# A change to a kernel

A Trainium2 kernel in raw Bass. Each change is traced through the code before it is run; then its result is given, and at the end why.

## The inputs

From the reference program:

~~~python
kernel_name = 'mk_gnn_resnorm_d2_gnn_r8_7d9b43'
_drawn_inputs = setup_inputs
def setup_inputs(seed: int=0):
    np.random.seed(seed)
    _w = jnp.asarray
    def _rec_inputs():
        import jax
        import jax.numpy as jnp
        _gk = jax.random.key(seed)
        x = 0.0001712 + 1 * jax.random.normal(jax.random.fold_in(_gk, 1), (12500, 16), jnp.float32)
        src = jax.random.randint(jax.random.fold_in(_gk, 2), (400000,), 0, 12500, jnp.int32)
        dst = jax.random.randint(jax.random.fold_in(_gk, 3), (400000,), 0, 12500, jnp.int32)
        _o = jnp.argsort(dst, stable=True)
        src = src[_o]
        dst = dst[_o]
        return (x, src, dst)
    x, src, dst = _rec_inputs()
    def _L0_gnn_setup():
        import jax, jax.numpy as jnp
        import numpy as np
        STALK_DIM = 16
        N_NODES = 6250
        N_EDGES = 50000
        HIDDEN = 64
        key = jax.random.key(seed)
        k1, k2, k3, k4 = jax.random.split(key, 4)
        d = STALK_DIM
        x = jax.random.normal(k1, (N_NODES, d), dtype=jnp.float32)
        edge_index = jax.random.randint(k2, (2, N_EDGES), 0, N_NODES, dtype=jnp.int64)
        W1 = jax.random.normal(k3, (HIDDEN, 2 * d), dtype=jnp.float32) * (1.0 / np.sqrt(2 * d))
        b1 = jnp.zeros((HIDDEN,), dtype=jnp.float32)
        W2 = jax.random.normal(k4, (d, HIDDEN), dtype=jnp.float32) * (1.0 / np.sqrt(HIDDEN))
        b2 = jnp.zeros((d,), dtype=jnp.float32)
        return {'x': x, 'edge_index': edge_index, 'W1': W1, 'b1': b1, 'W2': W2, 'b2': b2}
    _L0_gnn_all = _L0_gnn_setup()
    _L0_gnn_in = {k: v for k, v in _L0_gnn_all.items() if k in ('W1', 'b1', 'W2', 'b2')}
    del _L0_gnn_all
    def _L1_gnn_setup():
        import jax, jax.numpy as jnp
        import numpy as np
        key = jax.random.key(seed)
        k1, k2, k3, k4 = jax.random.split(key, 4)
        N, E, D = (12500, 400000, 16)
        x = jax.random.normal(k1, (N, D), dtype=jnp.float32)
        edge_index = jax.random.randint(k2, (2, E), 0, N, dtype=jnp.int64)
        s = 1.0 / np.sqrt(D)
        W1 = jax.random.normal(k3, (D, 16), dtype=jnp.float32) * s
        b1 = jnp.zeros((16,), dtype=jnp.float32)
        W2 = jax.random.normal(k4, (16, 16), dtype=jnp.float32) * s
        b2 = jnp.zeros((16,), dtype=jnp.float32)
        return {'x': x, 'edge_index': edge_index, 'W1': W1, 'b1': b1, 'W2': W2, 'b2': b2}
    _L1_gnn_all = _L1_gnn_setup()
    _L1_gnn_in = {k: v for k, v in _L1_gnn_all.items() if k in ('W1', 'b1', 'W2', 'b2')}
    del _L1_gnn_all
    return {'x': x, 'src': src, 'dst': dst, 'L0_gnn_W1': _L0_gnn_in['W1'], 'L0_gnn_b1': _L0_gnn_in['b1'], 'L0_gnn_W2': _L0_gnn_in['W2'], 'L0_gnn_b2': _L0_gnn_in['b2'], 'L1_gnn_W1': _L1_gnn_in['W1'], 'L1_gnn_b1': _L1_gnn_in['b1'], 'L1_gnn_W2': _L1_gnn_in['W2'], 'L1_gnn_b2': _L1_gnn_in['b2']}
def setup_inputs(seed=0):
    import zlib
    import numpy as np
    out = dict(_drawn_inputs(seed))
    spreads = {'L0_gnn_b1': (0.0, 0.8),
     'L0_gnn_b2': (0.0, 0.53),
     'L1_gnn_b1': (0.0, 0.1),
     'L1_gnn_b2': (0.0, 0.1)}
    factors = {}
    for name, (base, spread) in spreads.items():
        noise = np.random.default_rng([zlib.crc32(name.encode()), seed]).standard_normal(out[name].shape)
        drawn = base * np.exp(spread * noise) if base else spread * noise
        out[name] = jnp.asarray(drawn.astype(out[name].dtype))
    for name, factor in factors.items():
        out[name] = (out[name] * factor).astype(out[name].dtype)
    return out
~~~

## The kernel

This version passes the check below. Parts that the changes do not touch are left out, as marked.

~~~python
import math
import numpy as np
import concourse.bass as bass
import concourse.mybir as mybir
from contextlib import ExitStack
def ceil_div(a, b):
    return -(-a // b)
def gnn_kernel(nc, x, src, dst, mlp_w1, mlp_b1, mlp_w2, mlp_b2, gcn_w1, gcn_b1, gcn_w2, gcn_b2, out):
    F32, I32, BF16, U8 = mybir.dt.float32, mybir.dt.int32, mybir.dt.bfloat16, mybir.dt.uint8
    ALU, ACT, AX = mybir.AluOpType, mybir.ActivationFunctionType, mybir.AxisListType
    P = 128
    N, D = x.shape
# ... lines 13 to 16 left out
    NW = NB // 2
# ... lines 18 to 22 left out
    BANK = 512
# ... lines 24 to 26 left out
    CH = 8
    CPR = WID // CH
# ... lines 29 to 31 left out
    NST = 488
    assert NST * P >= (E + (CH - 1) * ROWS) // CH + ROWS * (NW - 1) + (P - 1) * NW
    LW = 512
    NONE = LW * P
    ZERO = NST * P
    FAR = 1 << 20
    BAD = (1 << 22) - 1
    G = NST // 2
# ... lines 40 to 44 left out
    HALF = NB // 2
# ... lines 46 to 53 left out
    XW = 3 * D
    RW = 3 * D + 2
    ctx = ExitStack()
    with ctx:
        ctx.enter_context(nc.allow_non_contiguous_dma(reason="small transposed weights"))
        def sb(name, shape, dt=F32, of=None):
            return (of or ctx).enter_context(nc.sbuf_tensor(name, shape, dt))
        def sem(name):
            return ctx.enter_context(nc.semaphore(name))
        def dram(name, shape, dt=F32):
            return nc.dram_tensor(name, shape, dt, kind="Internal").ap()
        dst_samples = dram("dst_samples", [P, BLOCKS])
        dst_blocks = dram("dst_blocks", [P * BLOCKS, BLOCK])
        key_rows = dram("key_rows", [EP, P])
        chunk_keys = dram("chunk_keys", [P * CPR, CH])
        dst_wide = dram("dst_wide", [P, WID], BF16)
        xd_rows = dram("xd_rows", [P * CPR, CH * XW])
        src_list = dram("src_list", [NONE, 1])
        dst_list = dram("dst_list", [NONE, 1])
# ... lines 73 to 79 stand in the diff
        before = sb("before", [P, P])
        first = sb("first", [P, P])
# ... lines 82 to 98 left out
        src_idx = sb("src_idx", [P, LW], I32)
        dst_idx = sb("dst_idx", [P, LW], I32)
# ... lines 101 to 141 left out
        pb = ExitStack()
# ... lines 143 to 165 left out
        seg_idx = sb("seg_idx", [P, COLS], I32, of=pb)
# ... lines 167 to 170 left out
        tots = sb("tots", [P, 2, NW], of=pb)
        sts_i = sb("sts_i", [P, 2, NW], I32, of=pb)
        sts = sb("sts", [P, 2, NW + 1], of=pb)
        sts_end = sb("sts_end", [P, 2, NW + 1], of=pb)
        lead = sb("lead", [P, 2, NW + 1], of=pb)
        cums = sb("cums", [P, NW], of=pb)
        shift = sb("shift", [P, 1], of=pb)
        at_src = sb("at_src", [P, NW], of=pb)
# ... lines 179 to 185 stand in the diff
        pad_c = sb("pad_c", [P, 1], of=pb)
        put_pad = sb("put_pad", [P, 1], I32, of=pb)
        val_pad = sb("val_pad", [P, 1], of=pb)
        lists = sb("lists", [P, 2, LW], of=pb)
        list_keep = sb("list_keep", [P, 2, LW], of=pb)
# ... lines 191 to 222 left out
        xs_buf = [sb(f"xs_buf{k}", [P, 2, CH, XW], of=pe_) for k in range(4)]
# ... lines 224 to 234 left out
        whole = [sb(f"whole{k}", [P, 2 * CH, 2, D], of=pe_) for k in range(2)]
# ... lines 236 to 240 left out
        msg_out = [sb(f"msg_out{k}", [P, 2, 2 * CH, RW], BF16, of=pe_) for k in range(2)]
        rel_st = [sb(f"rel_st{k}", [P, 2 * CH, 2], BF16, of=pe_) for k in range(2)]
        pe_.close()
        pf = ExitStack()
        ctx.enter_context(pf)
        got = [sb(f"got{k}", [P, 2, CH * RW], BF16, of=pf) for k in range(4)]
        lane_hot2 = [sb(f"lane_hotb{k}", [P, 2 * CH, 2 * P], BF16, of=pf) for k in range(2)]
        rel_neg2 = sb("rel_negb", [P, FAR_TILES2], of=pf)
        apart2 = sb("apartb", [P, FAR_TILES2, 2 * P], BF16, of=pf)
# ... lines 250 to 256 stand in the diff
        agg = sb("agg", [P, NB, D], of=pf)
        tmp = sb("tmp", [P, NB, D], of=pf)
        node_xt = sb("node_xt", [P, NG * P], of=pf)
        pf.close()
        ps = ctx.enter_context(nc.psum_tensor("ps", [P, 8 * BANK], F32))
# ... lines 262 to 282 left out
        ps_val = [ps[:, k * BANK:k * BANK + CH * 3 * D].rearrange("p (t c) -> p t c", c=3 * D) for k in range(4)]
# ... lines 284 to 301 left out
        list_zeroed, lists_cleared, none_cleared = sem("list_zeroed"), sem("lists_cleared"), sem("none_cleared")
# ... lines 303 to 319 left out
        xd_got = [sem(f"xd_got{k}") for k in range(4)]
# ... lines 321 to 326 left out
        lhot_ready, msgs_ready, group_done = sem("lhot_ready"), sem("msgs_ready"), sem("group_done")
        msgs_cleared, rest_ready, rel_copied, pieces_copied = sem("msgs_cleared"), sem("rest_ready"), sem("rel_copied"), sem("pieces_copied")
        pacc_ready, acc_added = sem("pacc_ready"), sem("acc_added")
        msg_stored = [sem(f"msg_stored{k}") for k in range(2)]
        got_rows = [sem(f"got_rows{k}") for k in range(4)]
        lhot2_ready = [sem(f"lhot2_ready{l}") for l in range(3)]
        pacc2_ready = [sem(f"pacc2_ready{l}") for l in range(3)]
# ... lines 334 to 338 left out
        val_copied = [sem(f"val_copied{l}") for l in range(2)]
        val_stored = [[sem(f"val_stored{l}_{k}") for k in range(2)] for l in range(2)]
        parts_ready = [sem(f"parts_ready{l}") for l in range(3)]
        nt_in, nt_ready, nt_copied, nh_ready = sem("nt_in"), sem("nt_ready"), sem("nt_copied"), sem("nh_ready")
        key_copied = sem("key_copied")
        xs_used = sem("xs_used")
# ... lines 345 to 357 left out
        flat = "a b -> (a b)"
        key_v = key_rows.rearrange(flat).rearrange("(p t) -> p t", p=P)
        dst_wide_v = dst_wide.rearrange(flat)
# ... lines 361 to 367 stand in the diff
        N_WEIGHTS = 3 * 4 + 2 + 2 + 2 + 2 + 2 * PER
        MARKS = 2 * NW + 1
        LAST = G // 4 - 1
        p3_done = sem("p3_done")
# ... lines 372 to 374 left out
        def _(sp):
# ... lines 376 to 383 left out
            sp.wait_ge(keys_ready, 1)
            sp.dma_start(key_v, key_f[:, :]).then_inc(keys_stored, 16)
# ... lines 386 to 394 stand in the diff
            sp.dma_start(dst_wide, dst_perm[:, :, :].rearrange("p j e -> p (j e)")).then_inc(sorted_stored, 16)
            sp.wait_ge(marks_put, 16 * MARKS)
            for l, of in enumerate((src_list, dst_list)):
# ... lines 398 to 400 left out
            def load_wide(row, e):
                sp.dma_start(dw_in[e][:, :], dst_wide_v[bass.ds(row * WID, WID)].partition_broadcast(P)).then_inc(dw_got[e], 16)
            def store_row(i, e):
                sp.wait_ge(rowx_copied, i * 2 + (e + 1))
                sp.dma_start(xd_v[:, bass.ds(i * 2 + e, 1), :],
# ... lines 406 to 408 left out
            with sp.Fori(0, P // 2 - 1) as i:
# ... lines 410 to 417 left out
            sp.wait_ge(turn_copied, 2)
            sp.dma_start(turn8_v, turned_8[:, :, :]).then_inc(wide_stored, 16)
# ... lines 420 to 459 stand in the diff
            sp.wait_ge(out_stored, 32)
        @block.gpsimd
        def _(pool):
# ... lines 463 to 486 left out
            def gather(into, table, index):
                return pool.indirect_dma_start(out=into, out_offset=None, in_=table,
                                               in_offset=bass.IndirectOffsetOnAxis(index, 0))
            pool.wait_ge(blocks_stored, 32)
            for s in range(PROBES):
                pool.wait_ge(probe_ready, s + 1)
                for h in range(HALF):
                    at = s % 2 * HALF + h
                    gather(found[:, h, :], dst_samples if s < 2 else dst_blocks, probe_i[:, at:at + 1]).then_inc(found_got, 16)
# ... lines 496 to 499 left out
            for c in range(COLS):
                gather(keys[0][:, c * P:(c + 1) * P], key_rows, seg_idx[:, c:c + 1]).then_inc(seg_got, 16)
            def mark(into, at, value):
                pool.indirect_dma_start(out=into, out_offset=bass.IndirectOffsetOnAxis(at, 0), in_=value, in_offset=None,
                                        bounds_check=NONE - 1, oob_is_err=False).then_inc(marks_put, 16)
            pool.wait_ge(lists_cleared, 32)
# ... lines 506 to 512 stand in the diff
            for s in range(NST):
                if s % 4 == 0:
                    pool.wait_ge(rowx_copied, 2 + s // 4)
                gather(src_key[:, s * CH:(s + 1) * CH], chunk_keys, src_idx[:, s:s + 1]).then_inc(keys_got, 16)
# ... lines 517 to 546 stand in the diff
            w1_t = mlp_w1.rearrange("o f -> f o")
            w2_t = mlp_w2.rearrange("o f -> f o")
# ... lines 549 to 570 left out
            with act.Fori(0, GROUPS // 2) as i:
# ... lines 572 to 574 left out
            def root(n):
                act.wait_ge(sqrt_in, n)
# ... lines 577 to 582 stand in the diff
                at = act.value_load(row_at[0:1, bass.ds(row, 1)], min_val=0, max_val=NW * 12 * D)
                act.activation(row_tab[e][:, :], parts[:, bass.ds(at, 12 * D)], ACT.Copy).then_inc(rtab_ready, 1)
            def copy_row(i, e, more=True, warm=True):
# ... lines 586 to 588 left out
                if warm:
                    act.wait_ge(xd_stored[e], i * 16)
                for c in range(0, COLS, 16):
                    d = min(c + 16, COLS)
                    last = act.activation(xd_out[e][:, c:d, 0:2 * D], ps_row[e][:, c:d, :], ACT.Copy)
# ... lines 594 to 613 left out
            def tables(i, q):
                for h in range(2):
                    at = act.value_load(wide_at[0:1, 0, bass.ds(i * 8 + (2 * q + h), 1)], min_val=0, max_val=NW * 12 * D)
                    last = act.activation(wide_tab[q % 2][:, h, :], parts[:, bass.ds(at, 12 * D)], ACT.Copy)
                last.then_inc(wtab_ready, 1)
            def put_x(i, q):
                s = q % 4
                act.wait_ge(px_ready, i * 4 + (q + 1))
                act.wait_ge(xd_got[s], i * 32 + (32 * (q // 4) + 32))
# ... lines 623 to 625 left out
                act.activation(pair[:, :, :, D:2 * D], xs_buf[s][:, :, :, 0:D], ACT.Copy).then_inc(x_ready, 1)
            def copy_rel(i, q):
# ... lines 628 to 630 left out
                act.activation(rel_st[q % 2][:, :, :], rel.unsqueeze(2).to_broadcast([P, 2 * CH, 2]), ACT.Copy).then_inc(rel_copied, 1)
            def far_hots(i, q):
                act.activation(rel_neg[:, :], src_rel[:, bass.ds(i * (8 * CH) + (2 * CH * q + NEAR), FAR_TILES)], ACT.Copy,
# ... lines 634 to 645 left out
            def copy_pieces(i, q):
                s = q % 2
# ... lines 648 to 654 stand in the diff
                for c, of in enumerate((whole[s], low[s])):
                    last = act.activation(msg_out[s][:, :, :, c * D:(c + 1) * D].rearrange("p s t c -> p t s c"), top_half(of), ACT.Copy)
                last.then_inc(pieces_copied, 1)
            def turn(i, q, ahead=2):
# ... lines 659 to 661 left out
                act.activation(xt[:, :], ps_t, ACT.Copy).then_inc(xt_copied, 1)
# ... lines 663 to 671 left out
                for h in range(2):
                    at = slice(h * 2 * P, (h + 1) * 2 * P)
# ... lines 674 to 680 left out
                if later(i, q, 2):
                    act.wait_ge(xs_used, i * 4 + (q - 1))
# ... lines 683 to 699 left out
            far_hots(LAST, 3)
            for q in (2, 3):
                copy_pieces(LAST, q)
            def far_hots2(l, i, q):
                act.activation(rel_neg2[:, :], dst_key[:, bass.ds(i * (8 * CH) + (2 * CH * q + NEAR2), FAR_TILES2), 0], ACT.Copy,
                               scale=-1.0).then_inc(neg2_ready, 1)
                act.wait_ge(neg2_ready, i * 4 + (l * G + q + 1))
                if l > 0 or later(i, q, 1):
                    act.wait_ge(far2_ready, i * 4 + (l * G + q))
# ... lines 709 to 711 left out
                act.wait_ge(apart2_ready, i * 4 + (l * G + q + 1))
                if later(i, q, 2):
                    act.wait_ge(pacc2_ready[l], i * 8 + (2 * q - 2))
# ... lines 715 to 721 stand in the diff
                               ACT.Copy).then_inc(key_copied, 1)
            act.wait_ge(pacc_ready, G)
            for q in range(4):
                copy_keys(0, q)
                act.wait_ge(key_copied, q + 1)
                far_hots2(0, 0, q)
            with act.Fori(1, G // 4) as i:
                for q in range(4):
                    copy_keys(i, q)
                    act.wait_ge(key_copied, i * 4 + (q + 1))
                    far_hots2(0, i, q)
            root(3)
            for l in range(2):
                act.wait_ge(nt_ready, l + 1)
                for c in range(0, NG * P, BANK):
                    e = min(c + BANK, NG * P)
                    last = act.activation(node_xt[:, c:e], ps_nt[:, c:e], ACT.Copy)
                last.then_inc(nt_copied, 1)
                act.wait_ge(parts_ready[l + 1], 1)
                def tables2(i, q):
                    for h in range(2):
                        at = act.value_load(wide_at[0:1, 1, bass.ds(i * 8 + (2 * q + h), 1)], min_val=0, max_val=NW * 6 * D)
                        last = act.activation(wide_tab2[q % 2][:, h, :], parts[:, bass.ds(at, 6 * D)], ACT.Copy)
                    last.then_inc(wtab2_ready[l], 1)
                def copy_vals(i, q, ahead=True, warm=True):
                    for h in range(2):
                        act.wait_ge(pval_ready[l], i * 8 + (2 * q + h + 1))
# ... lines 749 to 756 stand in the diff
                    copy_vals(0, q, warm=q >= 2)
                with act.Fori(1, LAST) as i:
                    for q in range(4):
                        copy_vals(i, q)
                for q in range(4):
                    copy_vals(LAST, q, ahead=q < 2)
                for q in range(4):
                    far_hots2(l + 1, 0, q)
                with act.Fori(1, G // 4) as i:
# ... lines 766 to 771 left out
        def _(pe):
# ... lines 773 to 822 left out
            def expand_row(i, e, warm=True):
# ... lines 824 to 827 left out
                for t in range(COLS):
                    for half in range(2):
                        for part in range(3):
                            at = (half * 3 + part) * 2 * D
# ... lines 832 to 848 left out
            def expand(i, q):
# ... lines 850 to 852 left out
                for h in range(2):
                    for t in range(CH):
                        for half in range(2):
                            for part in range(3):
                                at = (half * 3 + part) * 2 * D
# ... lines 858 to 861 left out
            def collect(i, q):
                s = q % 2
                pe.wait_ge(msgs_ready, i * 4 + (q + 1))
                pe.wait_ge(pieces_copied, i * 4 + (q + 1))
# ... lines 866 to 876 left out
            def turn(i, q, ahead=True):
# ... lines 878 to 886 left out
                for c in range(4):
                    rows = slice(c * 2 * D, (c + 1) * 2 * D)
# ... lines 889 to 897 left out
                for h in range(2):
                    pe.wait_ge(hid_ready, i * 8 + (2 * q + h + 1))
                    for t in range(CH):
                        at = (2 * h + t // 4) * P
                        last = mm(ps_v[:, h * CH + t, :], hid[:, t % 4, at:at + P], w2c[:, :], start=False, stop=h == 1 and t == CH - 1)
# ... lines 903 to 906 left out
            with pe.Fori(1, LAST) as i:
                for q in range(4):
                    turn(i, q)
            for q in range(4):
                turn(LAST, q, ahead=q < 3)
            for q in range(1, 4):
                collect(LAST, q)
# ... lines 914 to 920 stand in the diff
                        if warm:
# ... lines 922 to 928 stand in the diff
                        last.then_inc(pacc2_ready[l], 1)
                for q in range(4):
                    add_group(0, q, warm=q >= 2)
                with pe.Fori(1, G // 4) as i:
# ... lines 933 to 935 left out
            for l in (1, 2):
# ... lines 937 to 946 left out
                def expand_vals(i, q, warm=True):
# ... lines 948 to 950 left out
                    for h in range(2):
                        if warm:
                            pe.wait_ge(val_copied[l - 1], i * 8 + (2 * q + h - 3))
# ... lines 954 to 966 left out
        def _(dve):
# ... lines 968 to 970 left out
            def step(ins):
                done[0] += 1
                ins.then_inc(dve_done, 1)
                dve.wait_ge(dve_done, base[0] + done[0])
# ... lines 975 to 1002 left out
            def one_hots(e, col):
# ... lines 1004 to 1008 left out
                v.tensor_tensor(hot_hi[e][:, :, :], hi.to_broadcast([P, NB, T]), iota_lo[:, 0:NB, :], ALU.is_equal).then_inc(hot_ready, 1)
# ... lines 1010 to 1130 left out
            v.memset(list_keep[:, :, :], 0.0).then_inc(list_zeroed, 1)
# ... lines 1132 to 1143 left out
            at = 0
            p = 1
            while p < WID:
# ... lines 1147 to 1155 left out
                for n, k in enumerate(level):
# ... lines 1157 to 1194 left out
                    at = 1 - at
# ... lines 1196 to 1227 left out
            step(v.tensor_copy(sts[:, :, 0:NW], sts_i[:, :, :]))
            for l in range(2):
                last = v.tensor_tensor_scan(sts_end[:, l, 0:NW], ones[:, 0:NW], sts[:, l, 0:NW], 0.0, ALU.mult, ALU.add)
            step(last)
            v.tensor_copy(lead[:, :, NW:NW + 1], sts_end[:, :, NW - 1:NW])
            step(v.tensor_tensor(lead[:, :, 0:NW], sts_end[:, :, 0:NW], sts[:, :, 0:NW], ALU.subtract))
            step(v.tensor_scalar(lead[:, :, :], lead[:, :, :], float(P), None, ALU.mult))
            v.tensor_tensor(at_src[:, :], ps_fore[:, 0:NW], lead[:, 0, 0:NW], ALU.add)
            step(v.tensor_tensor_scan(small[0][:, 0:NW], ones[:, 0:NW], tots[:, 1, :], 0.0, ALU.mult, ALU.add))
            step(v.tensor_tensor(small[0][:, 0:NW], small[0][:, 0:NW], tots[:, 1, :], ALU.subtract))
            step(v.tensor_tensor(small[0][:, 0:NW], lead[:, 1, 0:NW], small[0][:, 0:NW], ALU.subtract))
            step(v.tensor_tensor(small[0][:, 0:NW], small[0][:, 0:NW], row_hot[:, :], ALU.mult))
            step(v.tensor_reduce(shift[:, :], small[0][:, 0:NW], AX.X, ALU.add))
# ... lines 1241 to 1256 stand in the diff
            v.tensor_tensor(put_pad[:, :], pad_c[:, :], small[2][:, 0:1], ALU.add)
            v.memset(val_pad[:, :], float(ZERO + 1)).then_inc(marks_ready, 1)
# ... lines 1259 to 1261 left out
            for c in range(LW // P):
                last = v.tensor_scalar(iota_w[:, c * P:(c + 1) * P], iota_f[:, :], float(c * P), None, ALU.add)
            step(last)
            for l in range(2):
# ... lines 1266 to 1271 stand in the diff
            for l in range(2):
                last = v.tensor_tensor_scan(list_val[:, l, :], list_keep[:, l, :], lists[:, l, :], 0.0, ALU.mult, ALU.add)
# ... lines 1274 to 1284 left out
            for l in range(2):
                last = v.tensor_tensor_scan(list_val[:, l, :], list_keep[:, l, :], lists[:, l, :], carry_c[:, l:l + 1], ALU.mult, ALU.add)
# ... lines 1287 to 1289 left out
            v.tensor_scalar(wide_at[0:1, 0, :], ps_wide[0][0:1, :], float(12 * D), None, ALU.mult)
            v.tensor_scalar(wide_at[0:1, 1, :], ps_wide[0][0:1, :], float(6 * D), None, ALU.mult)
            step(v.tensor_scalar(wide_at[0:1, 2, :], ps_wide[1][0:1, :], float(6 * D), None, ALU.mult))
            dve.wait_ge(vals_turned, 1)
            for l, (to, top) in enumerate(((src_idx, P * CPR - 1), (dst_idx, ZERO + P - 1))):
                last = v.tensor_scalar(to[:, :].rearrange("p (r c) -> p c r", c=LW // P),
                                       ps_list[l].rearrange("p (c r) -> p c r", r=P), -1.0, float(top), ALU.add, ALU.min)
# ... lines 1297 to 1303 stand in the diff
            v.memset(xd_out[1][:, :, :], 0.0).then_inc(xd_cleared, 1)
            def row_hots(i, e, warm=True):
                dve.wait_ge(dw_got[e], i * 16 + 16)
                if warm:
                    dve.wait_ge(rowx_ready, i * 2 + (e - 1))
                for half in range(2):
                    last = v.tensor_scalar(dst_hot[e][:, half, :], dw_in[e][:, :], slot_id[:, half:half + 1], None, ALU.is_equal)
                last.then_inc(dhot_ready, 1)
            for e in range(2):
                row_hots(0, e, warm=False)
            with dve.Fori(1, P // 2) as i:
# ... lines 1315 to 1320 left out
            dve.wait_ge(keys_got, 16 * NST)
# ... lines 1322 to 1329 left out
            v.tensor_tensor(src_rel[:, 0:n].rearrange("p (s c) -> p s c", c=CH), half_i[:, :].rearrange("p (s c) -> p s c", c=CH),
                            wide_base[:, 0:NST].unsqueeze(2).to_broadcast([P, NST, CH]), ALU.subtract).then_inc(rel_ready, 1)
# ... lines 1332 to 1352 left out
            def acc_at(i, q, h, kind):
                return dve.value_load(wide_at[0:1, kind, bass.ds(i * 8 + (2 * q + h), 1)], min_val=0, max_val=NW * 6 * D)
# ... lines 1355 to 1360 left out
            def lane_hots(i, q, piece):
                s, at = q % 2, slice(piece * 4, min(piece * 4 + 4, NEAR))
# ... lines 1363 to 1373 left out
            def turn(i, q, ahead=True, begins=True):
# ... lines 1375 to 1388 left out
                if sums:
                    at = [acc_at(i, q - 3, h, 1) for h in range(2)]
# ... lines 1391 to 1398 left out
                if ends:
                    dve.wait_ge(xs_used, i * 4 + q)
# ... lines 1401 to 1430 left out
                if ends:
                    need(b4)
                    if later(i, q, 3):
                        dve.wait_ge(pieces_copied, i * 4 + (q - 2))
                    v.tensor_tensor(whole[p][:, :, :, :], mb, pb_, ALU.subtract).then_inc(group_done, 1)
                    lane_hots(i, q - 1, 1)
                if begins:
                    need(a7)
                    v.tensor_tensor(mirr[s][:, :, ::-1, :], xw, pa_, ALU.subtract).then_inc(xs_used, 1)
                if ends:
                    dve.wait_ge(group_done, i * 4 + q)
                    v.tensor_tensor(low[p][:, :, :, :], whole[p][:, :, :, :], top_half(whole[p]), ALU.subtract).then_inc(rest_ready, 1)
# ... lines 1443 to 1449 stand in the diff
                last = v.memset(msg_out[k][:, :, :, :], 0.0)
            last.then_inc(msgs_cleared, 1)
# ... lines 1452 to 1459 left out
            with dve.Fori(1, LAST) as i:
# ... lines 1461 to 1464 left out
            base[0], done[0] = 0, begun + (LAST - 1) * LINKS * 4
            for q in range(4):
                turn(LAST, q, ahead=q < 2)
            turn(LAST, 4, ahead=False, begins=False)
            for q in range(2, 4):
                dve.wait_ge(pacc_ready, LAST * 4 + (q + 1))
                for h in range(2):
# ... lines 1472 to 1481 stand in the diff
                    if l == 0:
                        dve.wait_ge(key_copied, i * 4 + (q + 1))
                    if warm > 1:
                        dve.wait_ge(pacc2_ready[l], i * 8 + (2 * q - 2))
                    cuts = [0, 5, 9, NEAR2]
                    if warm > 0:
                        at = [acc_at(i, q - 1, h, 2) for h in range(2)]
                    for k in range(3):
                        t = slice(cuts[k], cuts[k + 1])
                        last = lanes(lane_hot2[s][:, t, :], rel[:, t, :], t.stop - t.start)
                        if k < 2 and warm > 0:
                            dve.wait_ge(pacc2_ready[l], i * 8 + (2 * q + k - 1))
                            add_at(i, q - 1, k, at[k], ps_sum[(q - 1) % 2 * 2 + k], acc2_added[l])
                    last.then_inc(lhot2_ready[l], 1)
                for q in range(4):
                    turn(0, q, warm=q)
                with dve.Fori(1, G // 4) as i:
                    for q in range(4):
                        turn(i, q)
                for h in range(2):
                    dve.wait_ge(pacc2_ready[l], LAST * 8 + (7 + h))
                    add_sums(LAST, 3, h, ps_sum[2 + h], acc2_added[l], 2)
                dve.wait_ge(acc2_added[l], 2 * G)
# ... lines 1505 to 1518 left out
            step(v.tensor_reduce(agg[:, :, :], acc_v, AX.X, ALU.add))
            step(v.tensor_tensor(agg[:, :, :], agg[:, :, :], per_node(dis), ALU.mult))
# ... lines 1521 to 1526 stand in the diff
            for l in (1, 2):
                step(v.memset(acc[:, :], 0.0))
# ... lines 1529 to 1532 left out
                def expand_hots(i, q, warm=True):
                    dve.wait_ge(sw2_got[l - 1][q], i * 16 + 16)
                    if warm:
                        dve.wait_ge(pval_ready[l - 1], i * 8 + (2 * q - 2))
                    for half in range(2):
                        last = v.tensor_scalar(wide_hot2[q % 2][:, half, :], sw_in2[q][:, :], slot_id[:, half:half + 1], None, ALU.is_equal)
# ... lines 1539 to 1544 left out
                dve.wait_ge(pval_ready[l - 1], 2 * G)
                dve.wait_ge(val_copied[l - 1], 2 * G)
# ... lines 1547 to 1574 left out
~~~

## The check

Each version is built for the chip and then run in the instruction-level simulator with its race detector on. The run must end, and the outputs must be finite and agree with the reference within bounds. A version can fail by a data race, a semaphore race, a deadlock, NaN or inf, wrong values, a read of memory that it has not written, or a refusal by the build. The simulator fills memory that was never written with NaN and refuses most reads of bytes that still belong to an earlier tile.

## Change 1, to the kernel above

~~~diff
--- before.py
+++ after.py
@@ -73,7 +73,6 @@
         src_wide = dram("src_wide", [LW, CH * P], BF16)
         src_byte = dram("src_byte", [LW, CH * P], U8)
         msg_rows = dram("msg_rows", [ZERO + P, CH * RW], BF16)
-        val_rows = dram("val_rows", [ZERO + P, CH * 3 * D], BF16)
         ident = sb("ident", [P, P])
         ident_b = sb("ident_b", [P, P], BF16)
         ones = sb("ones", [P, P])
@@ -179,7 +178,6 @@
         at_dst = sb("at_dst", [P, NW], of=pb)
         none_at = sb("none_at", [P, NW], of=pb)
         put_src = sb("put_src", [P, NW], I32, of=pb)
-        put_dst = sb("put_dst", [P, NW], I32, of=pb)
         val_src = sb("val_src", [P, NW], of=pb)
         val_dst = sb("val_dst", [P, NW], of=pb)
         pad_f = sb("pad_f", [P, NW + 1], of=pb)
@@ -250,7 +248,7 @@
         sw_in2 = [sb(f"sw_inb{k}", [P, 2 * CH * P], U8, of=pf) for k in range(4)]
         wide_hot2 = [sb(f"wide_hotb{k}", [P, 2, 2 * CH * P], BF16, of=pf) for k in range(2)]
         wide_tab2 = [sb(f"wide_tabb{k}", [P, 2, 6 * D], BF16, of=pf) for k in range(2)]
-        val_out = [sb(f"val_out{k}", [P, 2, CH, 3 * D], BF16, of=pf) for k in range(2)]
+        val_out = [sb(f"val_out{k}", [P, 2, CH, RW], BF16, of=pf) for k in range(2)]
         node_h = sb("node_h", [P, NBP, D], of=pf)
         node_t = sb("node_t", [P, NB, D], of=pf)
         rest_t = sb("rest_t", [P, NB, D], of=pf)
@@ -361,7 +359,6 @@
         src_wide_v = src_wide.rearrange(flat)
         xd_v = xd_rows.rearrange(flat).rearrange("(s e c) -> e s c", e=P, c=COLS * XW)
         msg_v = msg_rows[0:ZERO, :].rearrange("(s p) c -> p s c", p=P)
-        val_v = val_rows[0:ZERO, :].rearrange("(s p) c -> p s c", p=P)
         turn_v = src_wide_v.rearrange("(t k p) -> k t p", k=P, p=P)
         src_byte_v = src_byte.rearrange(flat)
         turn8_v = src_byte_v.rearrange("(t k p) -> k t p", k=P, p=P)
@@ -386,9 +383,6 @@
             sp.wait_ge(list_zeroed, 1)
             for to in (src_list, dst_list):
                 sp.dma_start(to.rearrange("(p c) o -> p (c o)", p=P), list_keep[:, 0, :]).then_inc(lists_cleared, 16)
-            zero_b = list_keep[:, :, :].rearrange("p l c -> p (l c)").bitcast(BF16)
-            sp.dma_start(msg_rows[ZERO:ZERO + P, :], zero_b[:, 0:CH * RW]).then_inc(none_cleared, 16)
-            sp.dma_start(val_rows[ZERO:ZERO + P, :], zero_b[:, 0:CH * 3 * D]).then_inc(none_cleared, 16)
             sp.wait_ge(sorted_ready, 1)
             sp.dma_start(chunk_keys.rearrange("(p c) k -> p (c k)", p=P), sorted_keys[:, :]).then_inc(sorted_stored, 16)
             sp.wait_ge(sorted_ready, 2)
@@ -420,40 +414,39 @@
             sp.wait_ge(wide_stored, 32)
             def load_src(to, got_it, g, of=src_wide_v):
                 sp.dma_start(to[:, :], of[bass.ds(g * (2 * CH * P), 2 * CH * P)].partition_broadcast(P)).then_inc(got_it, 16)
-            def store_msgs(i, q):
-                sp.wait_ge(msgs_ready, i * 4 + (q + 1))
-                sp.wait_ge(pieces_copied, i * 4 + (q + 1))
-                sp.dma_start(msg_v[:, bass.ds(i * 8 + 2 * q, 2), :],
-                             msg_out[q % 2][:, 0, :, :].rearrange("p (s t) c -> p s (t c)", s=2)).then_inc(msg_stored[q % 2], 16)
             for q in range(4):
                 load_src(sw_in[q], sw_got[q], q)
             for q in range(4):
                 sp.wait_ge(whot_ready, q + 1)
                 load_src(sw_in[q], sw_got[q], q + 4)
-            store_msgs(0, 0)
             with sp.Fori(1, LAST) as i:
                 for q in range(4):
                     sp.wait_ge(whot_ready, i * 4 + (q + 1))
                     load_src(sw_in[q], sw_got[q], i * 4 + (q + 4))
-                    store_msgs(i, q - 3)
-            for q in range(-3, 4):
-                store_msgs(LAST, q)
+            def load_rows(l, i, q, warm=True):
+                if warm:
+                    sp.wait_ge(pacc2_ready[l], i * 8 + (2 * q - 6))
+                sp.dma_start(got[q][:, :, :], msg_v[:, bass.ds(i * 8 + 2 * q, 2), :]).then_inc(got_rows[q], 16)
+            def load_all(l):
+                for q in range(4):
+                    load_rows(l, 0, q, warm=False)
+                with sp.Fori(1, G // 4) as i:
+                    for q in range(4):
+                        load_rows(l, i, q)
+            sp.wait_ge(p3_done, 1)
+            for k in range(2):
+                sp.wait_ge(msg_stored[k], 32 * (G // 2))
+            load_all(0)
             for l in range(2):
-                def store_vals(i, q):
-                    sp.wait_ge(val_copied[l], i * 8 + (2 * q + 2))
-                    sp.dma_start(val_v[:, bass.ds(i * 8 + 2 * q, 2), :],
-                                 val_out[q % 2][:, :, :, :].rearrange("p s t c -> p s (t c)")).then_inc(val_stored[l][q % 2], 16)
-                if l == 0:
-                    sp.wait_ge(p3_done, 1)
                 for q in range(4):
                     load_src(sw_in2[q], sw2_got[l][q], q, src_byte_v)
                 with sp.Fori(0, LAST) as i:
                     for q in range(4):
                         sp.wait_ge(whot2_ready[l], i * 4 + (q + 1))
                         load_src(sw_in2[q], sw2_got[l][q], i * 4 + (q + 4), src_byte_v)
-                        store_vals(i, q)
-                for q in range(4):
-                    store_vals(LAST, q)
+                for k in range(2):
+                    sp.wait_ge(val_stored[l][k], 32 * (G // 2))
+                load_all(l + 1)
             sp.wait_ge(out_ready, 1)
             sp.dma_start(out[0:(NB - 1) * P, :].rearrange(by_lo, l=P), agg[:, 0:NB - 1, :]).then_inc(out_stored, 16)
             sp.dma_start(out[(NB - 1) * P:N, :], agg[0:TAIL, NB - 1, :]).then_inc(out_stored, 16)
@@ -506,7 +499,7 @@
             pool.wait_ge(marks_ready, 1)
             for b in range(NW):
                 mark(src_list, put_src[:, b:b + 1], val_src[:, b:b + 1])
-                mark(dst_list, put_dst[:, b:b + 1], val_dst[:, b:b + 1])
+                mark(dst_list, put_src[:, b:b + 1], val_dst[:, b:b + 1])
             mark(dst_list, put_pad[:, :], val_pad[:, :])
             pool.wait_ge(sorted_stored, 32)
             pool.wait_ge(idx_ready, 1)
@@ -517,30 +510,32 @@
             for e in range(2):
                 pool.wait_ge(xd_stored[e], 16 * (P // 2))
             pool.wait_ge(wide_stored, 32)
-            for g in range(G):
-                if g >= 4:
-                    pool.wait_ge(xs_used, g - 3)
-                for h in range(2):
-                    gather(xs_buf[g % 4][:, h, :, :].rearrange("p t c -> p (t c)"), xd_rows,
-                           src_idx[:, 2 * g + h:2 * g + h + 1]).then_inc(xd_got[g % 4], 16)
-            def gather_rows(l, table, width):
+            def scatter(index, rows):
+                return pool.indirect_dma_start(out=msg_rows, out_offset=bass.IndirectOffsetOnAxis(index, 0), in_=rows, in_offset=None)
+            LAG = 7
+            pool.wait_ge(none_cleared, 16 * (NST // 4))
+            for g in range(G + LAG):
+                if g < G:
+                    if g >= 4:
+                        pool.wait_ge(xs_used, g - 3)
+                    for h in range(2):
+                        gather(xs_buf[g % 4][:, h, :, :].rearrange("p t c -> p (t c)"), xd_rows,
+                               src_idx[:, 2 * g + h:2 * g + h + 1]).then_inc(xd_got[g % 4], 16)
+                if g >= LAG:
+                    j = g - LAG
+                    pool.wait_ge(msgs_ready, j + 1)
+                    pool.wait_ge(pieces_copied, j + 1)
+                    for h in range(2):
+                        scatter(dst_idx[:, 2 * j + h:2 * j + h + 1],
+                                msg_out[j % 2][:, 0, h * CH:(h + 1) * CH, :].rearrange("p t c -> p (t c)")).then_inc(msg_stored[j % 2], 16)
+            for l in range(2):
+                for k in range(4):
+                    pool.wait_ge(got_rows[k], 16 * (G // 4) * (l + 1))
                 for g in range(G):
-                    if g >= 4:
-                        pool.wait_ge(pacc2_ready[l], 2 * (g - 4) + 2)
-                        if l == 0:
-                            pool.wait_ge(key_copied, g - 3)
                     for h in range(2):
-                        gather(got[g % 4][:, h, 0:CH * width], table,
-                               dst_idx[:, 2 * g + h:2 * g + h + 1]).then_inc(got_rows[g % 4], 16)
-            pool.wait_ge(p3_done, 1)
-            pool.wait_ge(none_cleared, 32)
-            for k in range(2):
-                pool.wait_ge(msg_stored[k], 16 * (G // 2))
-            gather_rows(0, msg_rows, RW)
-            for l in (1, 2):
-                for k in range(2):
-                    pool.wait_ge(val_stored[l - 1][k], 16 * (G // 2))
-                gather_rows(l, val_rows, 3 * D)
+                        pool.wait_ge(val_copied[l], 2 * g + h + 1)
+                        scatter(dst_idx[:, 2 * g + h:2 * g + h + 1],
+                                val_out[g % 2][:, h, :, :].rearrange("p t c -> p (t c)")).then_inc(val_stored[l][g % 2], 16)
         @block.scalar
         def _(act):
             act.wait_ge(weights_cleared, 1)
@@ -577,6 +572,12 @@
                 act.activation(st[1][:, :], st[0][:, :], ACT.Sqrt).then_inc(sqrt_out, 1)
             root(1)
             root(2)
+            act.wait_ge(list_zeroed, 1)
+            rows_flat = msg_rows[0:ZERO, :].rearrange("(p n) c -> p (n c)", p=P)
+            zero_b = list_keep[:, :, :].rearrange("p l c -> p (l c)").bitcast(BF16)
+            span = 4 * CH * RW
+            for c in range(0, NST * CH * RW, span):
+                act.dma_start(rows_flat[:, c:c + span], zero_b[:, 0:span]).then_inc(none_cleared, 16)
             act.wait_ge(at_ready, 1)
             act.wait_ge(xd_cleared, 1)
             def row_table(row, e):
@@ -648,7 +649,7 @@
                 act.wait_ge(rest_ready, i * 4 + (q + 1))
                 if later(i, q, 2):
                     act.wait_ge(pacc_ready, i * 4 + (q - 1))
-                    act.wait_ge(msg_stored[s], i * 32 + 16 * (q // 2))
+                    act.wait_ge(msg_stored[s], i * 64 + 32 * (q // 2))
                 else:
                     act.wait_ge(msgs_cleared, 1)
                 act.activation(msg_out[s][:, 0, :, 3 * D], dst_rel[:, bass.ds(i * (8 * CH) + 2 * CH * q, 2 * CH)], ACT.Copy)
@@ -715,7 +716,7 @@
                 act.activation(lane_hot2[q % 2][:, NEAR2:, :], apart2[:, :, :], ACT.Relu, scale=-1.0,
                                bias=ones[:, 0:1]).then_inc(far2_ready, 1)
             def copy_keys(i, q):
-                act.wait_ge(got_rows[q], i * 32 + 32)
+                act.wait_ge(got_rows[q], i * 16 + 16)
                 rel = got[q][:, :, :].rearrange("p h (t c) -> p h t c", c=RW)[:, :, :, 3 * D]
                 to = dst_key[:, bass.ds(i * (8 * CH) + 2 * CH * q, 2 * CH), :]
                 act.activation(to.rearrange("p (h t) k -> p h t k", h=2), rel.unsqueeze(3).to_broadcast([P, 2, CH, 2]),
@@ -749,8 +750,8 @@
                         if h == 1 and ahead:
                             tables2(i, q + 2)
                         if h == 0 and warm:
-                            act.wait_ge(val_stored[l][q % 2], i * 32 + 16 * (q // 2))
-                        act.activation(val_out[q % 2][:, h, :, :], ps_val[q % 2 * 2 + h], ACT.Copy).then_inc(val_copied[l], 1)
+                            act.wait_ge(val_stored[l][q % 2], i * 64 + 32 * (q // 2))
+                        act.activation(val_out[q % 2][:, h, :, 0:3 * D], ps_val[q % 2 * 2 + h], ACT.Copy).then_inc(val_copied[l], 1)
                 for q in range(2):
                     tables2(0, q)
                 for q in range(4):
@@ -914,7 +915,7 @@
             def sums(l):
                 def add_group(i, q, warm=True):
                     s = q % 2
-                    pe.wait_ge(got_rows[q], i * 32 + (l * G * 8 + 32))
+                    pe.wait_ge(got_rows[q], i * 16 + (l * G * 4 + 16))
                     pe.wait_ge(lhot2_ready[l], i * 4 + (q + 1))
                     pe.wait_ge(far2_ready, i * 4 + (l * G + q + 1))
                     for h in range(2):
@@ -922,7 +923,7 @@
                             pe.wait_ge(acc2_added[l], i * 8 + (2 * q + h - 3))
                         for t in range(CH):
                             for half in range(2):
-                                at = t * (RW if l == 0 else 3 * D)
+                                at = t * RW
                                 last = mm(ps_sum[q % 2 * 2 + h][:, half * 3 * D:(half + 1) * 3 * D],
                                           lane_hot2[s][:, h * CH + t, half * P:(half + 1) * P], got[q % 4][:, h, at:at + 3 * D],
                                           start=t == half == 0, stop=t == CH - 1 and half == 1)
@@ -1241,16 +1242,15 @@
             step(v.tensor_tensor(shift[:, :], shift[:, :], ps_fore[:, NW:NW + 1], ALU.add))
             step(v.tensor_scalar(at_dst[:, :], cums[:, :], shift[:, :], None, ALU.add))
             v.tensor_tensor(put_src[:, :], at_src[:, :], none_at[:, :], ALU.add)
-            v.tensor_tensor(put_dst[:, :], at_dst[:, :], none_at[:, :], ALU.add)
             step(v.tensor_scalar(small[1][:, 0:1], lane[:, :], float(CPR), 1.0, ALU.mult, ALU.add))
             v.tensor_scalar(val_src[:, :], rear[:, 0:NW], small[1][:, 0:1], None, ALU.add)
-            v.tensor_scalar(val_dst[:, :], at_src[:, :], 1.0, None, ALU.add)
-            step(v.tensor_scalar(pad_f[:, 0:NW], sts[:, 1, 0:NW], float(P), None, ALU.mult))
-            step(v.tensor_tensor(pad_f[:, 0:NW], pad_f[:, 0:NW], tots[:, 1, :], ALU.is_equal))
+            v.tensor_scalar(val_dst[:, :], at_dst[:, :], 1.0, None, ALU.add)
+            step(v.tensor_scalar(pad_f[:, 0:NW], sts[:, 0, 0:NW], float(P), None, ALU.mult))
+            step(v.tensor_tensor(pad_f[:, 0:NW], pad_f[:, 0:NW], tots[:, 0, :], ALU.is_equal))
             step(v.tensor_scalar(pad_f[:, 0:NW], pad_f[:, 0:NW], float(FAR), None, ALU.mult))
-            step(v.tensor_tensor(pad_f[:, 0:NW], pad_f[:, 0:NW], tots[:, 1, :], ALU.add))
-            v.tensor_copy(pad_f[:, NW:NW + 1], lead[:, 1, NW:NW + 1])
-            step(v.tensor_tensor(pad_f[:, 0:NW], pad_f[:, 0:NW], lead[:, 1, 0:NW], ALU.add))
+            step(v.tensor_tensor(pad_f[:, 0:NW], pad_f[:, 0:NW], tots[:, 0, :], ALU.add))
+            v.tensor_copy(pad_f[:, NW:NW + 1], lead[:, 0, NW:NW + 1])
+            step(v.tensor_tensor(pad_f[:, 0:NW], pad_f[:, 0:NW], lead[:, 0, 0:NW], ALU.add))
             step(v.tensor_tensor(pad_f[:, :], pad_f[:, :], ident[:, 0:NW + 1], ALU.mult))
             step(v.tensor_reduce(pad_c[:, :], pad_f[:, :], AX.X, ALU.add))
             step(v.tensor_scalar(small[2][:, 0:1], lane[:, :], float(NW), float(FAR), ALU.is_gt, ALU.mult))
@@ -1266,6 +1266,7 @@
                 last = v.tensor_scalar(ended[:, l, :], iota_w[:, :], end_c[:, l:l + 1], None, ALU.is_ge)
             last.then_inc(ended_ready, 1)
             dve.wait_ge(lists_loaded, 32)
+            dve.wait_ge(none_cleared, 16 * (NST // 4))
             v.tensor_scalar(list_keep[:, :, :], lists[:, :, :], 0.0, None, ALU.is_equal)
             step(v.tensor_scalar(lists[:, :, :], lists[:, :, :], 1.0, None, ALU.max))
             v.tensor_reduce(list_end[:, 2:4], list_keep[:, :, :], AX.X, ALU.min)
@@ -1297,7 +1298,6 @@
             last.then_inc(idx_ready, 1)
             dve.wait_ge(idx_ready, 1)
             dve.wait_ge(sorted_stored, 32)
-            dve.wait_ge(none_cleared, 32)
             dve.sem_inc(at_ready, 1)
             v.memset(xd_out[0][:, :, :], 0.0)
             v.memset(src_key[:, NST * CH:], 0.0)
@@ -1443,7 +1443,7 @@
                     lane_hots(i, q - 1, 2)
                     dve.wait_ge(rest_ready, i * 4 + q)
                     if later(i, q, 3):
-                        dve.wait_ge(msg_stored[p], i * 32 + 16 * ((q - 1) // 2))
+                        dve.wait_ge(msg_stored[p], i * 64 + 32 * ((q - 1) // 2))
                     v.tensor_tensor(msg_out[p][:, :, :, 2 * D:3 * D].rearrange("p s t c -> p t s c"), low[p][:, :, :, :],
                                     top_half(low[p]), ALU.subtract).then_inc(msgs_ready, 1)
             for k in range(2):
@@ -1472,10 +1472,9 @@
                     add_sums(LAST, q, h, ps_acc[h], acc_added, 1)
             dve.wait_ge(acc_added, 2 * G)
             for k in range(2):
-                dve.wait_ge(msg_stored[k], 16 * (G // 2))
+                dve.wait_ge(msg_stored[k], 32 * (G // 2))
             dve.sem_inc(p3_done, 2)
             def collect(l):
-                width = RW if l == 0 else 3 * D
                 def turn(i, q, warm=2):
                     s = q % 2
                     rel = dst_key[:, bass.ds(i * (8 * CH) + 2 * CH * q, 2 * CH), :]
@@ -1521,6 +1520,8 @@
             step(v.tensor_tensor(agg[:, :, :], agg[:, :, :], node_x[:, 0:NB, :], ALU.add))
             step(v.tensor_scalar(agg[:, :, :], agg[:, :, :], 0.0, None, ALU.max))
             step(v.tensor_tensor(agg[:, :, :], agg[:, :, :], node_x[:, 0:NB, :], ALU.add))
+            for k in range(2):
+                step(v.memset(val_out[k][:, :, :, :], 0.0))
             step(v.memset(node_h[:, :, :], 0.0))
             step(layernorm(3, node_h[:, 0:NB, :], agg[:, :, :]))
             v.tensor_copy(node_x[:, 0:NB, :], node_h[:, 0:NB, :]).then_inc(nt_in, 1)
~~~

### Trace

1. Hunks in order.
- DRAM `val_rows` and SBUF `put_dst` are removed.
- `val_out` widens from 3*D = 48 to RW = 50 columns.
- `val_v` is removed.
- SP loses the two zero DMAs on `none_cleared`.
- SP loses `store_msgs` and `store_vals` and gains `load_rows` (`msg_v` into `got[q]`, `got_rows[q]` +16).
- The `dst_list` marks use `put_src`.
- Pool scatters `msg_out` and `val_out` into `msg_rows` through `dst_idx`, LAG = 7. `gather_rows` is removed.
- ACT zero-fills `msg_rows[0:ZERO]` from `list_keep`.
- ACT, PE and DVE wait constants change on `msg_stored`, `val_stored`, `got_rows`. PE uses `at = t * RW`.
- DVE: `val_dst = at_dst + 1`, `pad_f` from list 0, the `none_cleared` wait moves, `val_out` gets a memset.

2. Constants: NST = 488, G = 244, LAST = 60, CH*RW = 400, ZERO = 62464.

3. Zero fill. span = 1600 and 195200/1600 = 122 = NST//4 DMAs, so `none_cleared` ends at 1952, the value that Pool and DVE wait for. `zero_b` holds 2048 bf16, at least 1600. ACT waits `list_zeroed`. DVE rewrites `list_keep` only after the new `none_cleared` wait. Is there a cycle? The fill follows `root(2)`, which needs `sqrt_in` 2 from DVE. Those increments are left out. The rows ZERO to ZERO+127 are no longer zeroed, and `msg_v` stops at ZERO, so nothing reads them.

4. Counts. `msg_stored[s]` gains 32 per group and 122 groups give 32*(G//2). `copy_pieces` for group 4i+q waits `i*64 + 32*(q//2)`. At i=0, q=2 this is 32 (group 0 complete). At i=1, q=1 it is 64 (groups 1, 3). At q=-1 it is 64i-32, for i=1 group 1, two before group 3. The next pair on that semaphore needs `pieces_copied` from the waiting copy, so the value is unambiguous. `got_rows[q]` gains 16 per load, 61 per layer: 976 = G*4, matching PE's `l*G*4` and Pool's `16*(G//4)*(l+1)`. These agree.

5. Can LAG = 7 deadlock? Pool at trip g issues gather g, then waits `msgs_ready` and `pieces_copied` g-6. DVE `turn(q)` increments `xs_used` for group q and `msgs_ready` for group q-1, the latter after `msg_stored` of group q-3. The scatter of group j is issued at trip j+7, after the wait `xs_used >= j+4` (while j+7 < G). That needs `xs_used` of group j+3, raised in turn j+3. In the same turn the wait on `msg_stored` of group j comes later in the printed order (`mirr ... xs_used`, then `rest_ready`, then `msg_stored`). So the DVE side resolves. ACT's `copy_pieces` for group j+2 waits on the scatter of j, hence on `xs_used` of j+3. `rest_ready` for j+2 is also raised in turn j+3 after `xs_used`, so the copy cannot start earlier anyway. Turn j+3 earlier waits `pieces_copied >= q-2 = j+1`, i.e. group j, which needs the scatter of j-2, needing `xs_used` of j+1, already raised. PE `collect` stands three groups behind. No cycle shows; LAG 7 is at the edge. The place of `copy_pieces` in ACT's turn is left out.

6. Refill of `got[q]`. `load_rows(l,i,q)` waits `pacc2_ready[l] >= 8i+2q-6`, which for g = 4i+q is 2(g-4)+2, the old PE guard. The removed `gather_rows` had a second wait: `if l == 0: pool.wait_ge(key_copied, g - 3)`. It guards ACT's read of `got[q]` in `copy_keys`. Is it still ordered by another path? DVE `collect` waits `key_copied >= i*4+q+1` when l == 0, before `lhot2_ready[0]`. PE `add_group` waits `lhot2_ready` before its matmuls and `pacc2_ready`. For g=4: `pacc2_ready >= 2` implies `lhot2_ready >= 1`, which implies `key_copied >= 1`. The chain closes it.

7. First loads of layer l+1 (`warm=False`) overwrite `got` after `val_stored[l]` is full. That follows `val_copied[l]`, `pval_ready`, `parts_ready[l+1]`, which come after DVE's `acc2_added[l] >= 2G` and PE's last reads. `got` takes bytes freed by `pe_.close()`, and SP waits `p3_done` before `load_all(0)`. `sw_in2` loads come later on SP, so they keep that guard. SP now reaches `sw_in2` after the last load waits `pacc2_ready[0]`, which depends on nothing later in SP.

8. Layer scatters overwrite `msg_rows` after all four `got_rows` reach 976*(l+1), so the reads of `load_all(l)` are complete. Loads of layer l+1 wait for full `val_stored[l]`. `copy_vals` for group g waits 32 per earlier group of the same parity. Could scatter h=0 of group g add before that wait? It needs `val_copied` 2g+1, which follows the wait. The memset of `val_out` uses `step` and precedes `nt_in`, then `nt_ready`, then the ACT copy, so columns 48 and 49 are written. `dst_key` is copied only in layer 0, so zeros in column 48 later do no harm.

9. Scatter destinations. `dst_idx` is clamped: `-1.0, float(top), ALU.add, ALU.min` with top = ZERO+127. The pad mark is ZERO+1, and the list scan counts upward from it, so pad slots get ZERO, ZERO+1, and so on up to the clamp. A window's pad run is under 128 slots, so it fits ZERO to ZERO+126. The tail run after `lead[:, 0, NW]` can span many supertiles, and every slot beyond 128 lands on ZERO+127. Whether `ended` alters this is left out. So pad rows are written by many scatters, and repeated within one. The Trainium skill, "DMA: Bandwidth & Descriptors", says repeated destination indices in one scatter leave one writer's data, and that two DMAs on one queue are not ordered in their writes. Values are unharmed since these rows are unread.

10. Are those writes ordered? The h=0 and h=1 scatters of one group are issued with no wait between them. Groups j and j+1 use different semaphores; `msgs_ready` and `pieces_copied` order the scatter of j+1 after group j-1, and while gathers remain the wait `xs_used >= j+5` in its trip orders it after group j too. NST*P = 62464 slots against roughly 50000 plus padding real chunks leaves tail supertiles; the assert bounds the need from above, so slack is likely. Two consecutive tail supertiles of one group both write row ZERO+127 with nothing between them. In the old code these rows were only read by gathers, so sharing was harmless. It is now an unordered write-after-write in DRAM, on dump rows.

11. Operands: indirect DMA on Pool, bf16 to bf16, `msg_out[:, 0, h*8:(h+1)*8, :]` is 400 contiguous elements, equal to a row. The ACT DMA has no cast. SBUF growth is 128 bytes per partition; the total cannot be formed. Unscattered destination slots keep zero from step 3, as the old pad rows did, and add nothing.

12. Weighing. Counts, refill and layer order close. The deadlock of step 5 is possible only through unseen lines. The printed lines show unordered scatters sharing the clamped row ZERO+127 and the other pad rows. The Trainium skill does not say how the race detector treats indirect destinations. Real rows in the same table are also scattered with no order, on disjoint rows. If footprints are per row, the pad rows conflict; if per table, every pair conflicts. The forecast is a DRAM data race at the first overlapping scatters, with a pass as the alternative.

Verdict before the run: it fails with a data race (chance of passing: 45 in 100).

### Result

The version failed with a data race.

~~~text
RaceCondition: Single-core race (core 0)
WRITE(msg_rows) without proper synchronization with prior op WRITE(msg_rows) that updates msg_stored0 to 3536, but this WRITE only waited on msg_stored0 >= 3520. Both are SDMA packets (numbered per (queue, engine) ring, over the whole run, in the order their producers registered them): prior is packet #1720 on SWDGE queue 0 (qPoolDynamic) engine 15; current is packets on SWDGE queue 0 (qPoolDynamic) engines 0,1,2,3,4,5,6,7,8,9,10,11,12,13,14,15 (#1721 on engine 0): one is a single packet on engine 15 and the other is sprayed over several engines, of which that one is not known to move, alone,  [cut]
Prior Instruction I-6454 :  PL DMACopy out=[dt.bfloat16@msg_rows_set:[[400, 62592], [1, 400]]] in=[dt.bfloat16@msg_out0_set:[[1600, 128], [1, 400]], dt.int32@dst_idx_set+440:[[512, 128], [1, 1]], R[Pool_last_index_6452]] queue=qPoolDynamic mode=Copy oob_is_err=True cce_op=AluOpType.bypass single_packet=False ant_dge_precooked=False  update:S[msg_stored0]+=16
Current Instruction I-6457 :  PL DMACopy out=[dt.bfloat16@msg_rows_set:[[400, 62592], [1, 400]]] in=[dt.bfloat16@msg_out0_set+400:[[1600, 128], [1, 400]], dt.int32@dst_idx_set+441:[[512, 128], [1, 1]], R[Pool_last_index_6455]] queue=qPoolDynamic mode=Copy oob_is_err=True cce_op=AluOpType.bypass single_packet=False ant_dge_precooked=False  update:S[msg_stored0]+=16
~~~

## Trying a fix

Step 10 found it. I-6454 and I-6457 are halves h=0 and h=1 of group 220 (`dst_idx` columns 440 and 441); 3520 is 32*110, 3536 one half more. A repair must keep pad slots from writing; `scatter` serves all layers. The message is cut.

~~~diff
--- before.py
+++ after.py
@@ -512,5 +512,6 @@
             pool.wait_ge(wide_stored, 32)
             def scatter(index, rows):
-                return pool.indirect_dma_start(out=msg_rows, out_offset=bass.IndirectOffsetOnAxis(index, 0), in_=rows, in_offset=None)
+                return pool.indirect_dma_start(out=msg_rows, out_offset=bass.IndirectOffsetOnAxis(index, 0), in_=rows, in_offset=None,
+                                               bounds_check=ZERO - 1, oob_is_err=False)
             LAG = 7
             pool.wait_ge(none_cleared, 16 * (NST // 4))
~~~

Every pad slot holds at least `ZERO`, so `bounds_check=ZERO - 1` drops it, repeats inside one scatter included, as `mark` drops its `FAR` offsets. Real rows are distinct and `load_rows` stops below `ZERO`. The semaphore counts should stay, since a dropped element has no bearing on the increment of 16. The risks are a tail scatter with all 128 slots dropped, and a fault in the layer loads or the value scatters that this race hid; a pass is likelier. Chance of passing: 80 in 100.

The patched version passed the check.

The run confirms that dropping indices from `ZERO` up ends the race; the patched version was not run on a chip. The patch cures the fault, adds no wait and keeps the scatters' overlap. "A repair must keep pad slots from writing" is too strong: a semaphore wait between such scatters would also order them. "Every pad slot holds at least `ZERO`" rests partly on left-out lines. By the printed lines, nothing now touches the last P rows of `msg_rows`.

## Why change 1 failed

The deciding rule is in the Trainium skill, "DMA: Bandwidth & Descriptors": two DMAs on one queue are not ordered in their writes. That the shared row is a pad row follows from the repair, which adds no wait and spares every row below `ZERO`. Before the change these rows were zeroed once, behind `none_cleared`, and then only gathered. On such a pad row only the checker objects, since `msg_v` stops at `ZERO` and no printed line reads beyond it; a chip was not run.

The trace in hindsight. The forecast was right. Steps 9 and 10 decided it, and hold: pad slots of different scatters get the same rows, and the h=0 and h=1 scatters of one group are "issued with no wait between them". The message names no row. The pair of group 220 may share ZERO+127 or lower pad rows, since each pad mark starts the count again at `ZERO`.

The result answers step 12's doubt: a first report this late, after many pairs of unordered scatters into one table, points to footprints by row. It supports step 10's guess that "slack is likely". Step 9 rested on left-out lines for `ended`. Step 3's cycle question and step 5's LAG deadlock rested on left-out lines too; the patched version keeps `LAG = 7` and the zero fill and ends in the simulator. Repeated indices within one scatter were not reported; the bounds check likely removes them too.

To carry over. When a gather through clamped or padded indices becomes a scatter, check whether the pad index sends two unordered DMAs to the same destination row. A row that was safe to share for reads is then written twice; dropping those indices or ordering the DMAs by a wait cures the race.
